# Gated cross-attention with skip path, then a LoRA feed-forward layer

A Trainium2 kernel in raw Bass, and a series of changes to it. Each change is traced through the code, then its result is given.

The first phase walks the batches with `batches(emit, eng)`: the engines compute energies, a softmax and the attention sum tile by tile, with operands split into F16 high and low parts, and the results are stored to a DRAM scratch. The second phase turns the weights block by block through the `w_stage` buffers, adds the LoRA product in the same PSUM bank, and keeps the split weights in `wh` and `wl`. Row tiles then pass through the four slots of `xring`: each is normalised into `u2`, transposed in 32x32 blocks into `turned(r)`, spread back into `u2` by 16 DMAs, split into `u2t`, multiplied into the four `ps_f` banks and stored. Within each block, order between engines and DMAs is set by explicit semaphores with counted thresholds.

## The inputs

The reference program's inputs, by name, type and shape:

~~~text
x: float32 [16, 256, 2048]
ctx_1024: float32 [16, 256, 512]
g_xattn: float32 [1]
g_ffn: float32 [1]
L0_xattn_Wq: float32 [256, 256]
L0_xattn_Wk: float32 [256, 256]
L0_xattn_Wv: float32 [256, 256]
L0_xattn_Wskip: float32 [256, 256]
L0_ffn_lora_A: float32 [8, 16, 2048]
L0_ffn_lora_B: float32 [8, 2048, 16]
L0_ffn_W: float32 [2048, 2048]
L0_ffn_bias: float32 [2048]
L0_ffn_lora_weights: float32 [8]
~~~

## The kernel

This version passes the check below. Parts that the changes do not touch are left out, as marked.

~~~python
from contextlib import ExitStack
import concourse.bass as bass
from concourse import mybir
F32 = mybir.dt.float32
F16 = mybir.dt.float16
U32 = mybir.dt.uint32
ALU = mybir.AluOpType
ACT = mybir.ActivationFunctionType
AX = mybir.AxisListType
RMAX = bass.bass_isa.ReduceOp.max
P = 128
EXPONENT = 0x7F800000
TINY = 1e-30
EPS = 1e-5
U_EXP = 10
P_EXP = 14
IN_EXP = 6
GV_EXP = -7
W_EXP = 14
LORA_SCALE = 2.0
def flamingo_kernel(nc, x, ctx_in, g_xattn, g_ffn, wq, wk, wv, wskip, lora_a, lora_b, w, bias,
                    lora_weights, out):
    B, C, N = x.shape
    M = ctx_in.shape[2]
    NADAPT, RANK, D = lora_a.shape
    O = w.shape[0]
    CT = C // P
    MT = M // P
    CH = 512
    NQ = N // CH
    TPC = CH // P
    TPB = N // P
    KT = D // P
    OC = O // CH
    ST = B * C // P
    XPB = CT * NQ
    assert CT == 2 and MT == 4 and NQ == 4 and TPC == 4 and NADAPT * RANK == P
    x1_dram = nc.dram_tensor("x1_scratch", [B, C, N], F32, kind="Internal").ap()
# ... lines 39 to 43 left out
    with ExitStack() as outer:
        def sem(name):
            return outer.enter_context(nc.semaphore(name))
        def keep(name, shape, dt):
            return outer.enter_context(nc.sbuf_tensor(name, shape, dt))
# ... lines 49 to 59 left out
        fscale = keep("fscale", [P, 1], F32)
        a_ffn = keep("a_ffn", [P, 1], F32)
        a_nat = xring[:, 1, :]
        w_stage = [t.rearrange("p (t d) -> p t d", t=4)
                   for t in (xring[:, 2, :], xring[:, 3, :], xring[:, 0, :], u2[:, :])]
        b_nat = u2[:, :].rearrange("p (t n r) -> p t n r", n=NADAPT, r=RANK)
        s_ident0 = sem("s_ident0")
        s_ident = sem("s_ident")
        s_lora_in = sem("s_lora_in")
        s_wstage = [sem(f"s_wstage{i}") for i in range(4)]
        def stage_of(blk):
            return blk % 4 if blk < 12 else blk % 2
        def load_w_block(eng, blk):
            oc, db = blk // 4, blk % 4
            src = w[oc * CH:(oc + 1) * CH, db * 512:(db + 1) * 512].rearrange("(t p) d -> p t d", p=P)
            eng.dma_start(w_stage[stage_of(blk)], src).then_inc(s_wstage[stage_of(blk)], 16)
        with ExitStack() as phase:
            def sb(name, shape, dt):
                return phase.enter_context(nc.sbuf_tensor(name, shape, dt))
            def ps(name):
                return phase.enter_context(nc.psum_tensor(name, [P, CH], F32))
# ... lines 81 to 186 left out
            SCANS = O * D // (P * 1024)
            SPB = SCANS // B
            assert SPB == 2
            w_pieces = w.rearrange("o (h d) -> (o h) d", d=1024).rearrange("(n p) d -> n p d", p=P)
            LAG = 7
            def piece(b, par, s, first):
                if first and s < LAG:
                    return None
                q, rest = divmod(s - LAG if s >= LAG else s - LAG + TPB, 2 * CT)
                return (b, par, q, rest // 2, rest % 2) if s >= LAG else (b - 1, 1 - par, q, rest // 2, rest % 2)
            GV = {9: 0, 10: 1, 11: 2, 12: 3}
            def batches(emit, eng):
                emit(0, 0, True, False)
                with eng.Fori(0, (B - 2) // 2) as i:
                    emit(2 * i + 1, 1, False, False)
                    emit(2 * i + 2, 0, False, False)
                emit(B - 1, (B - 1) % 2, False, True)
            with nc.Block() as block:
                @block.sync
                def _(sp):
                    def store_x1(b, par, q, ct, n):
                        sp.wait_ge(s_x1, n + 1)
                        sp.dma_start(x1_rows[b, :, ct, q * CH:(q + 1) * CH],
                                     xb[:, par, ct, q * CH:(q + 1) * CH]).then_inc(s_x1_stored[q], 16)
                    def load_x(b, par, q):
                        sp.dma_start(xb[:, par, :, q * CH:(q + 1) * CH], x_rows[b, :, :, q * CH:(q + 1) * CH]
                                     ).then_inc(s_x_in[par][q], 16)
                    for i, t in enumerate((wq, wk, wv, wskip)):
                        sp.dma_start(w_nat[:, i, :, :], t.rearrange("(t p) c -> p t c", p=P)
                                     ).then_inc(s_w_in[i // 2], 16)
                    sp.dma_start(ctxr[:, :, :], ctx_rows[0, :, :, :]).then_inc(s_ctx_in, 16)
                    sp.dma_start(gates[:, 0:1], g_xattn.rearrange("(a n) -> a n", a=1).to_broadcast([P, 1])
                                 ).then_inc(s_gates_in, 16)
                    sp.dma_start(gates[:, 1:2], g_ffn.rearrange("(a n) -> a n", a=1).to_broadcast([P, 1])
                                 ).then_inc(s_gates_in, 16)
                    for q in range(NQ):
                        load_x(0, 0, q)
                    sp.dma_start(biasg[:, :], bias.rearrange("(a n) -> a n", a=1).to_broadcast([P, O])
                                 ).then_inc(s_bias_in, 16)
                    def load_ffn_weights():
                        sp.dma_start(a_nat, lora_a.rearrange("n r d -> (n r) d")).then_inc(s_lora_in, 16)
                        for n in range(NADAPT):
                            sp.dma_start(coef[n * RANK:(n + 1) * RANK, :],
                                         lora_weights[n:n + 1].rearrange("(a n) -> a n", a=1).to_broadcast([RANK, 1])
                                         ).then_inc(s_lora_in, 16)
                        load_w_block(sp, 0)
                        load_w_block(sp, 1)
                        load_w_block(sp, 2)
                        for n in range(NADAPT):
                            sp.dma_start(b_nat[:, :, n, :], lora_b[n].rearrange("(p t) r -> p t r", p=P)
                                         ).then_inc(s_lora_in, 16)
                    def emit(b, par, first, last):
                        if not last:
                            sp.wait_ge(s_ctxl, b + 1)
                            sp.dma_start(ctxr[:, :, :], ctx_rows[b + 1, :, :, :]).then_inc(s_ctx_in, 16)
                        for q in range(NQ):
                            if not first and q >= 2:
                                for ct in range(CT):
                                    store_x1(b - 1, 1 - par, q, ct, XPB * (b - 1) + CT * q + ct)
                            if not last:
                                if not first:
                                    sp.wait_ge(s_x1_stored[q], 16 * CT * b)
                                load_x(b + 1, 1 - par, q)
                        if first:
                            load_ffn_weights()
                        for q in range(2):
                            for ct in range(CT):
                                store_x1(b, par, q, ct, XPB * b + CT * q + ct)
                    batches(emit, sp)
                    for q in (2, 3):
                        for ct in range(CT):
                            store_x1(B - 1, (B - 1) % 2, q, ct, XPB * (B - 1) + CT * q + ct)
                    for q in range(NQ):
                        sp.wait_ge(s_x1_stored[q], 16 * CT * B)
                @block.gpsimd
                def _(pool):
                    nc.gpsimd.memset(ident[:, :], 0.0).then_inc(s_ident0, 1)
                    nc.gpsimd.memset(minus_half[:, :], -0.5).then_inc(s_half, 1)
                    pool.wait_ge(s_ident0, 1)
                    nc.gpsimd.affine_select(out=ident[:, :], in_=ident[:, :], compare_op=ALU.not_equal, fill=1.0,
                                            base=0, pattern=[[-1, P]], channel_multiplier=1).then_inc(s_ident, 1)
                    def rstd_of(b, par):
                        pool.wait_ge(s_vare, b + 1)
                        nc.gpsimd.tensor_tensor(rstd[:, par, :], vare[:, :], minus_half[:, 0:CT],
                                                ALU.pow).then_inc(s_rstd, 1)
                    def u_low(b, q):
                        for ct in range(CT):
                            pool.wait_ge(s_uh, 8 * b + 2 * q + ct + 1)
                            cols = slice(q * CH, (q + 1) * CH)
                            nc.gpsimd.tensor_tensor(ul[:, ct, cols], u32[:, ct, :], uh[:, ct, cols],
                                                    ALU.subtract).then_inc(s_ul, 1)
                    def ctx_max(b):
                        pool.wait_ge(s_cmax, b + 1)
                        nc.gpsimd.tensor_tensor(idle_pool[:, :], minus_half[:, 0:1], minus_half[:, 1:2], ALU.add)
                        nc.gpsimd.partition_all_reduce(cmaxa[:, :], cmax[:, :], P, RMAX).then_inc(s_cmaxa, 1)
                    pool.wait_ge(s_half, 1)
                    ctx_max(0)
                    pool.wait_ge(s_wmax, 3)
                    nc.gpsimd.partition_all_reduce(wmaxa[:, :], wmax[:, :], P, RMAX).then_inc(s_wmaxa, 1)
                    rstd_of(0, 0)
                    u_low(0, 0)
                    u_low(0, 1)
                    pool.wait_ge(s_bias_in, 16)
                    pool.wait_ge(s_tanh, 1)
                    nc.gpsimd.tensor_scalar(biasg[:, :], biasg[:, :], tg[:, 1:2], None, ALU.mult).then_inc(s_biasg, 1)
                    def emit(b, par, first, last):
                        if not last:
                            ctx_max(b + 1)
                        u_low(b, 2)
                        u_low(b, 3)
                        if not last:
                            rstd_of(b + 1, 1 - par)
                            u_low(b + 1, 0)
                            u_low(b + 1, 1)
                    batches(emit, pool)
                    pool.wait_ge(s_fmax, 3)
                    nc.gpsimd.partition_all_reduce(fmaxa[:, :], fmax[:, :], P, RMAX).then_inc(s_fmaxa, 1)
                @block.scalar
                def _(act):
                    act.wait_ge(s_gates_in, 32)
                    nc.scalar.activation(tg[:, :], gates[:, :], ACT.Tanh).then_inc(s_tanh, 1)
                    def ctx_high(b):
                        act.wait_ge(s_csc, 4 * b + 4)
                        nc.scalar.activation(ctxh[:, :, :], ctxr[:, :, :], ACT.Copy,
                                             scale=cscale[:, 0:1]).then_inc(s_ctxh, 1)
                    def gv_high(b, par, k):
                        act.wait_ge(s_gv_ps, 4 * b + k + 1)
                        dst = gh[:, par, k, :] if k < 2 else \
                            vh[:, par, 2 * k - 4:2 * k - 2, :].rearrange("p t c -> p (t c)")
                        nc.scalar.activation(dst, ps_gv[k][:, :], ACT.Copy, scale=2.0 ** GV_EXP).then_inc(s_gvh, 1)
# ... lines 317 to 341 left out
                    def p_high(j, s):
                        act.wait_ge(s_t, j + 1)
                        nc.scalar.activation(pth[:, (s // TPC) % 2, :, (s % TPC) * P:(s % TPC + 1) * P],
                                             ps_t[s % 2][:, :].rearrange("p (t n) -> p t n", t=MT),
                                             ACT.Copy, scale=2.0 ** P_EXP).then_inc(s_pth, 1)
                    def p_normalise(j, s):
                        act.wait_ge(s_rinv, j + 1)
                        nc.scalar.activation(pf[:, s % 4, :], pf[:, s % 4, :], ACT.Copy,
                                             scale=rinv[:, s % 4:s % 4 + 1]).then_inc(s_pn, 1)
                    def load_piece(n, i):
                        act.dma_start(wscan[:, i, :], w_pieces[n, :, :]).then_inc(s_scan_in[i], 16)
# ... lines 353 to 361 left out
                    load_piece(0, 0)
                    def emit(b, par, first, last):
                        for s in range(TPB):
                            if not last and s - 1 in GV:
                                gv_high(b + 1, 1 - par, GV[s - 1])
                            exp_tile(b, par, s, first)
                            if not (first and s < 1):
                                p_normalise(TPB * b + s - 1, (s - 1) % TPB)
                            if not (first and s < 2):
                                p_high(TPB * b + s - 2, (s - 2) % TPB)
                            if s == 2:
                                u_high(b, 2, None if first else XPB * b - 2)
                            if s == 6:
                                u_high(b, 3, None if first else XPB * b)
                            if not last and s == 5:
                                ctx_high(b + 1)
                            if not last and s == 13:
                                u_high(b + 1, 0, XPB * b + 2)
                            if not last and s == 14:
                                u_high(b + 1, 1, XPB * b + 4)
                            if s in (4, 11):
                                scan(b, 0 if s == 4 else 1, last and s == 11)
# ... lines 384 to 388 left out
                def _(dve):
                    def stats_of(b, par, q, ct):
                        if ct == 0:
                            dve.wait_ge(s_x_in[par][q], 8 * (b - par) + 16)
                        nc.vector.bn_stats(stats[:, ct, q, :], xb[:, par, ct, q * CH:(q + 1) * CH]
                                           ).then_inc(s_stats, 1)
                    def aggregate(b, par):
# ... lines 396 to 402 left out
                        nc.vector.tensor_scalar(vare[:, :], mv[:, :, 1], EPS, 2.0 ** (-2 * U_EXP),
                                                ALU.add, ALU.mult).then_inc(s_vare, 1)
                    def normalise(b, par, q):
                        if q == 0:
                            dve.wait_ge(s_rstd, b + 1)
                            dve.wait_ge(s_mean, b + 1)
                        for ct in range(CT):
# ... lines 410 to 412 left out
                            nc.vector.tensor_scalar(u32[:, ct, :], xb[:, par, ct, q * CH:(q + 1) * CH],
                                                    mean[:, par, ct:ct + 1], rstd[:, par, ct:ct + 1],
                                                    ALU.subtract, ALU.mult).then_inc(s_u32, 1)
                    def ctx_absmax(b):
                        dve.wait_ge(s_ctx_in, 16 * (b + 1))
                        nc.vector.tensor_reduce(cmax[:, :], ctxr[:, :, :], AX.XY, ALU.max,
                                                apply_absolute_value=True).then_inc(s_cmax, 1)
                    def power_of_two(dst, rec, scale, src, exponent, sem_, base):
                        nc.vector.tensor_scalar(rec, src, TINY, None, ALU.max).then_inc(sem_, 1)
                        dve.wait_ge(sem_, base + 1)
                        nc.vector.tensor_scalar(dst.bitcast(U32), rec.bitcast(U32), EXPONENT, None,
# ... lines 424 to 426 left out
                        dve.wait_ge(sem_, base + 3)
                        nc.vector.tensor_scalar(scale, rec, 2.0 ** exponent, None, ALU.mult).then_inc(sem_, 1)
                    def ctx_scale(b, par):
                        dve.wait_ge(s_cmaxa, b + 1)
# ... lines 431 to 433 left out
                    def attention_scale(b, par):
                        dve.wait_ge(s_csc, 4 * b + 2)
                        nc.vector.tensor_tensor(a_att[:, par:par + 1], cpow[:, :], c_att[:, :], ALU.mult
                                                ).then_inc(s_a_att, 1)
                    def ctx_low(b):
                        dve.wait_ge(s_ctxh, b + 1)
                        dve.wait_ge(s_csc, 4 * b + 4)
                        nc.vector.scalar_tensor_tensor(
                            out=ctxl[:, :, :].rearrange("p t m -> p (t m)"), in0=ctxr[:, :, :].rearrange("p t m -> p (t m)"),
                            scalar=cscale[:, 0:1], in1=ctxh[:, :, :].rearrange("p t m -> p (t m)"),
                            op0=ALU.mult, op1=ALU.subtract).then_inc(s_ctxl, 1)
                    def gv_low(b, par, k):
                        dve.wait_ge(s_gvh, 4 * b + k + 1)
# ... lines 447 to 461 left out
                    def row_sum(j, s):
                        dve.wait_ge(s_exp, j + 1)
                        nc.vector.reciprocal(rinv[:, s % 4:s % 4 + 1], rsum[:, s % 4:s % 4 + 1]).then_inc(s_rinv, 1)
# ... lines 465 to 527 left out
                    def emit(b, par, first, last):
                        for s in range(TPB):
                            j = TPB * b + s
                            if s - 1 in GV:
                                if last:
                                    bt_quarter(GV[s - 1])
                                else:
                                    gv_low(b + 1, 1 - par, GV[s - 1])
                            row_max(b, par, s)
                            if not (first and s < 1):
                                row_sum(j - 1, (s - 1) % TPB)
                            if not (first and s < 3):
                                p_low(j - 3, (s - 3) % TPB)
                            if s > 0 and piece(b, par, s - 1, first):
                                add_piece(piece(b, par, s - 1, first))
                            elif s == 0 and not first:
                                add_piece(piece(b - 1, 1 - par, TPB - 1, False))
                            if s == 2:
                                normalise(b, par, 2)
                            if s == 6:
                                normalise(b, par, 3)
                            if not last:
                                if s == 2:
                                    ctx_absmax(b + 1)
                                if s == 4:
                                    ctx_scale(b + 1, 1 - par)
                                if s == 5:
                                    ctx_low(b + 1)
                                if s == LAG + 1:
                                    attention_scale(b + 1, 1 - par)
                                if s in STATS:
                                    stats_of(b + 1, 1 - par, STATS[s], 0)
                                    stats_of(b + 1, 1 - par, STATS[s], 1)
                                if s == 12:
                                    aggregate(b + 1, 1 - par)
                                if s == 13:
                                    normalise(b + 1, 1 - par, 0)
                                if s == 14:
                                    normalise(b + 1, 1 - par, 1)
                            elif s == 5:
                                dve.wait_ge(s_lora_in, 16 * (1 + 2 * NADAPT))
                                max_of_lora(0, a_nat)
                            elif s == 14:
                                dve.wait_ge(s_gv, 4 * B + 4)
                                max_of_lora(1, bt[:, :])
                            elif s == 15:
                                dve.wait_ge(s_scanned, SCANS)
                                nc.vector.tensor_reduce(fmax[:, 2:3], wabs[:, :], AX.X, ALU.max).then_inc(s_fmax, 1)
# ... lines 576 to 581 left out
                    def max_of_lora(i, t):
                        nc.vector.tensor_reduce(fmax[:, i:i + 1], t, AX.X, ALU.max,
                                                apply_absolute_value=True).then_inc(s_fmax, 1)
                    def ffn_scale():
# ... lines 586 to 592 left out
                        nc.vector.tensor_scalar(a_ffn[:, :], fpow[:, :], tg[:, 1:2], 2.0 ** (-U_EXP - W_EXP),
                                                ALU.mult, ALU.mult).then_inc(s_fsc, 1)
                    STATS = {3: 0, 6: 1, 9: 2, 11: 3}
                    batches(emit, dve)
# ... lines 597 to 604 left out
                @block.tensor
                def _(pe):
                    def split_product(dst, terms, finish):
                        ops = [(lo_l if k == 2 else hi_l, lo_r if k == 1 else hi_r)
# ... lines 609 to 611 left out
                        if finish is not None:
                            ins.then_inc(finish, 1)
                    pe.wait_ge(s_w_in[0], 32)
                    for k in range(CT):
                        for o in range(CT):
                            ins = nc.tensor.matmul(ps_wt[0][:, k * C:(k + 1) * C], w_nat[:, 1, o, k * P:(k + 1) * P],
                                                   w_nat[:, 0, o, :], start=o == 0, stop=o == CT - 1)
                    ins.then_inc(s_wt_ps, 1)
                    pe.wait_ge(s_ident, 1)
                    pe.wait_ge(s_w_in[1], 32)
                    for i in (1, 2):
                        for k in range(CT):
# ... lines 624 to 627 left out
                    def g_or_v(b, par, k):
                        if k == 0:
                            pe.wait_ge(s_ctxl, b + 1)
                        if k < 2:
                            rows = slice(k * P, (k + 1) * P)
# ... lines 633 to 641 left out
                    for k in range(4):
                        if k % 2 == 0:
                            pe.wait_ge(s_wtl, k // 2 + 1)
                        g_or_v(0, 0, k)
                    pe.wait_ge(s_wtl, 3)
                    def energy(b, par, s, first):
                        j = TPB * b + s
                        if s % TPC == 0:
                            pe.wait_ge(s_ul, 8 * b + 2 * (s // TPC) + 2)
                        if s == 0:
                            pe.wait_ge(s_gv, 4 * b + 2)
                        if not (first and s < 2):
                            pe.wait_ge(s_exp, j - 1)
                        split_product(ps_e[s % 2][:, :],
                                      [((uh[:, k, s * P:(s + 1) * P], ul[:, k, s * P:(s + 1) * P]),
                                        (gh[:, par, k, :], gl[:, par, k, :])) for k in range(CT)], s_energy)
                    def transpose_p(j, s):
                        pe.wait_ge(s_pn, j + 1)
                        if not (isinstance(j, int) and j < 2):
                            pe.wait_ge(s_ptl, j - 1)
                        for mt in range(MT):
                            ins = nc.tensor.transpose(ps_t[s % 2][:, mt * P:(mt + 1) * P],
                                                      pf[:, s % 4, mt * P:(mt + 1) * P], ident[:, :])
                        ins.then_inc(s_t, 1)
                    def transpose_lora_b(k):
                        if k == 0:
                            pe.wait_ge(s_lora_in, 16 * (1 + 2 * NADAPT))
                        for t in range(4):
                            ins = nc.tensor.transpose(ps_gv[k][:, t * P:(t + 1) * P],
# ... lines 671 to 673 left out
                    def sum_piece(what, first):
# ... lines 675 to 679 left out
                        if q == 0 and first:
                            pe.wait_ge(s_gv, k + 1)
                        elif q == 1:
                            pe.wait_ge(s_gv, 4 * (b + 1) + k + 1)
                        else:
                            pe.wait_ge(s_x1 if is_att else s_skip_add, n - 1)
                        if not is_att:
                            split_product(ps_s[ct][:, :],
# ... lines 688 to 690 left out
                        if ct == 0:
                            pe.wait_ge(s_ptl, TPB * b + TPC * (q + 1))
                            if q == 0:
                                pe.wait_ge(s_gv, 4 * b + 4)
                        split_product(ps_a[ct][:, :],
                                      [((vh[:, par, m, rows], vl[:, par, m, rows]),
                                        (pth[:, q % 2, m, :], ptl[:, q % 2, m, :])) for m in range(MT)], s_att)
                    def emit(b, par, first, last):
                        for s in range(TPB):
                            energy(b, par, s, first)
                            if s in GV:
                                k = GV[s]
                                pe.wait_ge(s_x1 if k % 2 else s_skip_add, XPB * b + k // 2 + 1)
                                if last:
                                    transpose_lora_b(k)
                                else:
                                    g_or_v(b + 1, 1 - par, k)
                            if piece(b, par, s, first):
                                sum_piece(piece(b, par, s, first), first)
                            if not (first and s < 2):
                                transpose_p(TPB * b + s - 2, (s - 2) % TPB)
# ... lines 712 to 716 left out
        with ExitStack() as phase:
            def sb(name, shape, dt):
                return phase.enter_context(nc.sbuf_tensor(name, shape, dt))
            def ps(name):
                return phase.enter_context(nc.psum_tensor(name, [P, CH], F32))
            wh = sb("wh", [P, OC * KT, CH], F16)
            wl = sb("wl", [P, OC * KT, CH], F16)
            u2t = sb("u2t", [P, 2, 2, KT, P], F16)
            stats2 = sb("stats2", [P, 4, 6], F32)
            mv2 = sb("mv2", [P, 2], F32)
            vare2 = sb("vare2", [P, 1], F32)
            rstd2 = sb("rstd2", [P, 1], F32)
            GROUPS = P // 32
            ps_w = [ps(f"ps_w{i}") for i in range(4)]
            ps_f = [ps(f"ps_f{i}") for i in range(OC)]
            def turned(r):
                return u2t[:, r % 2, :, :, :].rearrange("p h t n -> p (h t n)").bitcast(F32)
            s_unit = sem("s_unit")
            s_wh = sem("s_wh")
            s_wl = sem("s_wl")
            s_row_in = [sem(f"s_row_in{i}") for i in range(4)]
            s_out_stored = sem("s_out_stored")
            s_stats2 = sem("s_stats2")
            s_aggr2 = sem("s_aggr2")
            s_vare2 = sem("s_vare2")
# ... lines 742 to 745 left out
            s_spread = sem("s_spread")
            s_u2h = sem("s_u2h")
            s_u2l = sem("s_u2l")
            s_f = sem("s_f")
            s_out = sem("s_out")
            def rows_part(k):
                return u2[:, :].rearrange("p (j t n) -> p t j n", j=GROUPS, t=KT)[:, 4 * k:4 * k + 4, :, :]
            def split_part(r, lo, k):
                return u2t[:, r % 2, lo, 4 * k:4 * k + 4, :].rearrange("p t (j n) -> p t j n", j=GROUPS)
            ROWS_AT = {10: 0, 11: 1, 12: 2, 13: 3}
            def row_tiles(emit, eng):
                for r in range(4):
                    emit(r, 0, r, r == 0, False)
                with eng.Fori(1, ST // 4 - 1) as i:
                    for r in range(4):
                        emit(4 * i + r, i, r, False, False)
                for r in range(4):
                    emit(ST - 4 + r, ST // 4 - 1, r, False, r == 3)
            with nc.Block() as block:
                @block.sync
                def _(sp):
                    def load_row(i, r):
                        sp.dma_start(xring[:, r, :], x1_tiles[i, :, :]).then_inc(s_row_in[r], 16)
                    def spread(i, r):
                        sp.wait_ge(s_turned, i + 1)
                        for j in range(GROUPS):
                            for g in range(GROUPS):
                                sp.dma_start(u2[g * 32:(g + 1) * 32, j * CH:(j + 1) * CH],
                                             turned(r)[j * 32:(j + 1) * 32, g * CH:(g + 1) * CH]
                                             ).then_inc(s_spread, 16)
                    load_w_block(sp, 3)
                    for blk in range(4, 16):
                        if blk == 15:
                            spread(0, 0)
                        if blk == 14:
                            sp.wait_ge(s_unit, 4 * 11)
                            load_row(0, 0)
                        sp.wait_ge(s_unit, 4 * (blk - 1 if blk >= 14 else blk - 3))
                        load_w_block(sp, blk)
                    sp.wait_ge(s_unit, OC * KT)
                    load_row(1, 1)
                    load_row(2, 2)
                    def emit(i, f, r, first, last):
                        if not (isinstance(i, int) and i + 3 >= ST):
                            if not first:
                                sp.wait_ge(s_out_stored, 16 * i)
                            load_row(i + 3, (r + 3) % 4)
                        if not last:
                            spread(i + 1, r + 1)
                        if last:
                            for oc in range(OC):
                                sp.wait_ge(s_out, OC * i + oc + 1)
                                sp.dma_start(out_tiles[i, :, oc * CH:(oc + 1) * CH],
                                             xring[:, r, oc * CH:(oc + 1) * CH]).then_inc(s_out_stored, 16)
                        else:
                            sp.wait_ge(s_out, OC * (i + 1))
                            sp.dma_start(out_tiles[i, :, :], xring[:, r, :]).then_inc(s_out_stored, 16)
                    row_tiles(emit, sp)
                    sp.wait_ge(s_out_stored, 16 * (ST - 1 + OC))
                @block.gpsimd
                def _(pool):
                    def prepare(i, r):
                        pool.wait_ge(s_vare2, i + 1)
                        nc.gpsimd.tensor_tensor(rstd2[:, :], vare2[:, :], minus_half[:, 0:1],
                                                ALU.pow).then_inc(s_rstd2, 1)
                        pool.wait_ge(s_u2, i + 1)
                        nc.gpsimd.tensor_tensor(xring[:, r, :], xring[:, r, :], biasg[:, :],
                                                ALU.add).then_inc(s_xbias, 1)
                    def emit(i, f, r, first, last):
                        if not last:
                            prepare(i + 1, (r + 1) % 4)
                    prepare(0, 0)
                    row_tiles(emit, pool)
                @block.scalar
                def _(act):
                    def w_high(oc, kt):
                        act.wait_ge(s_unit, KT * oc + kt + 1)
                        nc.scalar.activation(wh[:, bass.ds(KT * oc + kt, 1), :], ps_w[kt % 4][:, None, :],
                                             ACT.Copy, scale=fscale[:, 0:1]).then_inc(s_wh, 1)
                    def u2_high(i, r, ks):
                        for k in ks:
                            if k == 0:
                                act.wait_ge(s_spread, 16 * GROUPS * GROUPS * (i + 1))
                            nc.scalar.activation(split_part(r, 0, k), rows_part(k), ACT.Copy).then_inc(s_u2h, 1)
                    def emit(i, f, r, first, last):
                        if not last:
                            u2_high(i + 1, r + 1, range(4))
                    with act.Fori(0, OC - 1) as oc:
                        for kt in range(KT):
                            w_high(oc, kt)
                    for kt in range(KT):
                        w_high(OC - 1, kt)
                        if kt in ROWS_AT:
                            u2_high(0, 0, [ROWS_AT[kt]])
                    row_tiles(emit, act)
                @block.vector
                def _(dve):
                    def row_stats(i, f, r, qs):
                        if qs[0] == 0:
                            dve.wait_ge(s_row_in[r], 16 * (f + 1))
                        for q in qs:
                            nc.vector.bn_stats(stats2[:, q, :], xring[:, r, q * CH:(q + 1) * CH]).then_inc(s_stats2, 1)
                    def row_aggregate(i):
                        dve.wait_ge(s_stats2, 4 * (i + 1))
                        nc.vector.tensor_copy(idle_dve[:, :], minus_half[:, 0:1])
                        nc.vector.bn_aggr(mv2[:, :], stats2[:, :, :].rearrange("p q s -> p (q s)")).then_inc(s_aggr2, 1)
                        dve.wait_ge(s_aggr2, i + 1)
                        nc.vector.tensor_scalar(vare2[:, :], mv2[:, 1:2], EPS, 2.0 ** (-2 * U_EXP),
                                                ALU.add, ALU.mult).then_inc(s_vare2, 1)
                    def row_normalise(i, r):
                        dve.wait_ge(s_rstd2, i + 1)
                        if isinstance(i, int) and i == 0:
                            dve.wait_ge(s_unit, KT * (OC - 1))
                        else:
                            dve.wait_ge(s_u2l, 4 * i)
                        nc.vector.tensor_scalar(
                            u2[:, :].rearrange("p (g t a) -> p t g a", g=GROUPS, t=KT),
                            xring[:, r, :].rearrange("p (t g a) -> p t g a", g=GROUPS, t=KT),
                            mv2[:, 0:1], rstd2[:, 0:1], ALU.subtract, ALU.mult).then_inc(s_u2, 1)
                        dve.wait_ge(s_u2, i + 1)
                        if not (isinstance(i, int) and i < 2):
                            dve.wait_ge(s_f, OC * (i - 1))
                        nc.vector.transpose(turned(r), u2[:, :]).then_inc(s_turned, 1)
                    def u2_low(i, r, ks):
                        for k in ks:
                            dve.wait_ge(s_u2h, 4 * i + k + 1)
                            nc.vector.tensor_tensor(split_part(r, 1, k), rows_part(k), split_part(r, 0, k),
                                                    ALU.subtract).then_inc(s_u2l, 1)
                    def finish(i, r, oc):
                        dve.wait_ge(s_f, OC * i + oc + 1)
                        if oc == 0:
                            dve.wait_ge(s_xbias, i + 1)
                        o = xring[:, r, oc * CH:(oc + 1) * CH]
                        nc.vector.scalar_tensor_tensor(out=o, in0=ps_f[oc][:, :], scalar=a_ffn[:, 0:1], in1=o,
                                                       op0=ALU.mult, op1=ALU.add).then_inc(s_out, 1)
                    def w_low(oc, kt):
                        dve.wait_ge(s_wh, KT * oc + kt + 1)
                        n = bass.ds(KT * oc + kt, 1)
                        nc.vector.scalar_tensor_tensor(
                            out=wl[:, n, :], in0=ps_w[kt % 4][:, None, :], scalar=fscale[:, 0:1],
                            in1=wh[:, n, :], op0=ALU.mult, op1=ALU.subtract).then_inc(s_wl, 1)
                    with dve.Fori(0, OC - 1) as oc:
                        for kt in range(KT):
                            w_low(oc, kt)
                    for kt in range(KT):
                        w_low(OC - 1, kt)
                        if kt < 2:
                            row_stats(0, 0, 0, (2 * kt, 2 * kt + 1))
                        if kt == 2:
                            row_aggregate(0)
                        if kt == 3:
                            row_normalise(0, 0)
                        if kt in ROWS_AT:
                            u2_low(0, 0, [ROWS_AT[kt]])
                    def emit(i, f, r, first, last):
                        if not last:
                            row_stats(i + 1, f + (1 if r == 3 else 0), (r + 1) % 4, range(4))
                            row_aggregate(i + 1)
                            row_normalise(i + 1, (r + 1) % 4)
                        finish(i, r, 0)
                        if not last:
                            u2_low(i + 1, r + 1, (0, 1))
                        finish(i, r, 1)
                        if not last:
                            u2_low(i + 1, r + 1, (2, 3))
                        finish(i, r, 2)
                        finish(i, r, 3)
                    row_tiles(emit, dve)
                @block.tensor
                def _(pe):
                    def unit(oc, kt):
                        stage = stage_of(4 * (OC - 1) + kt // 4) if isinstance(oc, int) and oc == OC - 1 else kt // 4
                        if kt % 4 == 0:
                            if isinstance(oc, int) and oc == OC - 1:
                                pe.wait_ge(s_wstage[stage], 16 * (OC + kt // 8))
                            else:
                                pe.wait_ge(s_wstage[stage], 16 * (oc + 1))
                        if not (isinstance(oc, int) and oc == 0 and kt < 4):
                            pe.wait_ge(s_wl, KT * oc + kt - 3)
                        for t in range(4):
                            nc.tensor.matmul(ps_w[kt % 4][:, t * P:(t + 1) * P],
                                             w_stage[stage][:, t, (kt % 4) * P:(kt % 4 + 1) * P],
                                             ident[:, :], is_transpose=True, start=t == 0, stop=False)
                        nc.tensor.matmul(ps_w[kt % 4][:, :], a_nat[:, kt * P:(kt + 1) * P],
                                         bt[:, bass.ds(CH * oc, CH)], start=False, stop=True).then_inc(s_unit, 1)
                    for kt in range(KT):
                        unit(0, kt)
                    with pe.Fori(1, OC - 1) as oc:
                        for kt in range(KT):
                            unit(oc, kt)
                    def product(i, r, oc):
                        if oc == 0:
                            pe.wait_ge(s_u2l, 4 * (i + 1))
                        if isinstance(i, int) and i == 0:
                            pe.wait_ge(s_wl, KT * (oc + 1))
                        if not (isinstance(i, int) and i == 0):
                            pe.wait_ge(s_out, OC * (i - 1) + oc + 1)
                        for kt in range(KT):
                            hi, lo = u2t[:, r % 2, 0, kt, :], u2t[:, r % 2, 1, kt, :]
                            n = oc * KT + kt
                            nc.tensor.matmul(ps_f[oc][:, :], hi, wh[:, n, :], start=kt == 0, stop=False)
                            nc.tensor.matmul(ps_f[oc][:, :], hi, wl[:, n, :], start=False, stop=False)
                            ins = nc.tensor.matmul(ps_f[oc][:, :], lo, wh[:, n, :], start=False,
                                                   stop=kt == KT - 1)
                        ins.then_inc(s_f, 1)
                    for kt in range(KT):
                        unit(OC - 1, kt)
                    def emit(i, f, r, first, last):
                        for oc in range(OC):
                            product(i, r, oc)
                    row_tiles(emit, pe)
_INS = ["x", "ctx_1024", "g_xattn", "g_ffn", "L0_xattn_Wq", "L0_xattn_Wk", "L0_xattn_Wv", "L0_xattn_Wskip",
        "L0_ffn_lora_A", "L0_ffn_lora_B", "L0_ffn_W", "L0_ffn_bias", "L0_ffn_lora_weights"]
def kernel(**inputs):
# ... lines 960 to 965 left out
    for name in _INS:
        a = _np.ascontiguousarray(inputs[name])
        arrays[f"in_{name}"] = a
        args.append(nc.dram_tensor(f"in_{name}", a.shape, _mybir.dt.from_np(a.dtype), kind="ExternalInput").ap())
    args.append(nc.dram_tensor("out_0", inputs["x"].shape, _mybir.dt.float32, kind="ExternalOutput").ap())
# ... lines 971 to 974 left out
~~~

## The check

Each version is built for the chip and then run in the instruction-level simulator with its race detector on. The run must end, and the outputs must be finite and agree with the reference within bounds. A version can fail by a data race (a PSUM bank conflict among them), a semaphore race, a deadlock, NaN or inf, wrong values, a read of memory that it has not written, or a refusal by the build. The simulator fills memory that was never written with NaN and refuses most reads of bytes that still belong to an earlier tile.

## Change 1, to the kernel above

~~~diff
--- before.py
+++ after.py
@@ -66,9 +66,9 @@
         s_ident0 = sem("s_ident0")
         s_ident = sem("s_ident")
         s_lora_in = sem("s_lora_in")
-        s_wstage = [sem(f"s_wstage{i}") for i in range(4)]
+        s_wstage = [sem(f"s_wstage{i}") for i in range(5)]
         def stage_of(blk):
-            return blk % 4 if blk < 12 else blk % 2
+            return blk % 4 if blk < 12 else (0, 1, 4, 0)[blk - 12]
         def load_w_block(eng, blk):
             oc, db = blk // 4, blk % 4
             src = w[oc * CH:(oc + 1) * CH, db * 512:(db + 1) * 512].rearrange("(t p) d -> p t d", p=P)
@@ -729,6 +729,8 @@
             GROUPS = P // 32
             ps_w = [ps(f"ps_w{i}") for i in range(4)]
             ps_f = [ps(f"ps_f{i}") for i in range(OC)]
+            w_stage.append(u2t[:, 1, :, :, :].rearrange("p h t n -> p (h t n)").bitcast(F32)
+                           .rearrange("p (t d) -> p t d", t=4))
             def turned(r):
                 return u2t[:, r % 2, :, :, :].rearrange("p h t n -> p (h t n)").bitcast(F32)
             s_unit = sem("s_unit")
@@ -774,14 +776,15 @@
                                              turned(r)[j * 32:(j + 1) * 32, g * CH:(g + 1) * CH]
                                              ).then_inc(s_spread, 16)
                     load_w_block(sp, 3)
-                    for blk in range(4, 16):
-                        if blk == 15:
-                            spread(0, 0)
-                        if blk == 14:
-                            sp.wait_ge(s_unit, 4 * 11)
-                            load_row(0, 0)
-                        sp.wait_ge(s_unit, 4 * (blk - 1 if blk >= 14 else blk - 3))
+                    load_w_block(sp, 14)
+                    for blk in range(4, 14):
+                        sp.wait_ge(s_unit, 4 * (blk - 3))
                         load_w_block(sp, blk)
+                    sp.wait_ge(s_unit, 4 * 11)
+                    load_row(0, 0)
+                    sp.wait_ge(s_unit, 4 * 13)
+                    load_w_block(sp, 15)
+                    spread(0, 0)
                     sp.wait_ge(s_unit, OC * KT)
                     load_row(1, 1)
                     load_row(2, 2)
@@ -917,7 +920,7 @@
                         stage = stage_of(4 * (OC - 1) + kt // 4) if isinstance(oc, int) and oc == OC - 1 else kt // 4
                         if kt % 4 == 0:
                             if isinstance(oc, int) and oc == OC - 1:
-                                pe.wait_ge(s_wstage[stage], 16 * (OC + kt // 8))
+                                pe.wait_ge(s_wstage[stage], 16 * {12: 4, 13: 4, 14: 1, 15: 5}[12 + kt // 4])
                             else:
                                 pe.wait_ge(s_wstage[stage], 16 * (oc + 1))
                         if not (isinstance(oc, int) and oc == 0 and kt < 4):
~~~

The change adds a fifth weight stage over `u2t[:, 1]` for block 14, loads that block early, stages block 15 in `xring[:, 2]`, and issues `spread(0, 0)` after the last block load. Two things are to be checked: whether `unit` has finished reading block 14 from `u2t[:, 1]` before `turned(1)` is written, and whether the `s_wstage` thresholds in `unit` match the loads made into each stage.

`turned(1)` is the F32 view of `u2t[:, 1]`, the bytes that hold block 14. `unit` reads them at `kt` 8 to 11 of the last pass, units 57 to 60 of 64. The first write of `turned(1)` is `nc.vector.transpose` in `row_normalise(1, 1)`. Ahead of it the vector engine waits on `s_row_in[1]` in `row_stats`, and SP issues `load_row(1, 1)` only after `sp.wait_ge(s_unit, OC * KT)`, which is 64. Each unit's closing matmul adds one and matmuls complete in program order, so every read of block 14 is over. Row 0 uses `u2t[:, 0]`.

Stage 0 receives blocks 0, 4, 8, 12 and 15, stage 1 receives 1, 5, 9 and 13, and stage 4 receives 14 alone. The last pass waits for 64, 64, 16 and 80: each is the count once that very block has landed. Block 12 is issued at `s_unit` 36, after block 8's units, and block 15 at 52, after block 12's. `spread(0, 0)` stands behind block 15, so its wait on `s_turned` holds back no load that `unit` needs.

Verdict: it passes the check.

Result: the version passed the check.

## Change 2, on top of change 1

~~~diff
--- before.py
+++ after.py
@@ -754,7 +754,7 @@
                 return u2[:, :].rearrange("p (j t n) -> p t j n", j=GROUPS, t=KT)[:, 4 * k:4 * k + 4, :, :]
             def split_part(r, lo, k):
                 return u2t[:, r % 2, lo, 4 * k:4 * k + 4, :].rearrange("p t (j n) -> p t j n", j=GROUPS)
-            ROWS_AT = {10: 0, 11: 1, 12: 2, 13: 3}
+            ROWS_AT = {12: 0, 13: 1, 14: 2, 15: 3}
             def row_tiles(emit, eng):
                 for r in range(4):
                     emit(r, 0, r, r == 0, False)
@@ -769,9 +769,11 @@
                     def load_row(i, r):
                         sp.dma_start(xring[:, r, :], x1_tiles[i, :, :]).then_inc(s_row_in[r], 16)
                     def spread(i, r):
-                        sp.wait_ge(s_turned, i + 1)
-                        for j in range(GROUPS):
-                            for g in range(GROUPS):
+                        early = [(0, 0), (0, 1), (1, 0), (1, 1)]
+                        for half in range(2):
+                            sp.wait_ge(s_turned, 2 * i + half + 1)
+                            for j, g in [(j, g) for j in range(GROUPS) for g in range(GROUPS)
+                                         if ((j, g) in early) == (half == 0)]:
                                 sp.dma_start(u2[g * 32:(g + 1) * 32, j * CH:(j + 1) * CH],
                                              turned(r)[j * 32:(j + 1) * 32, g * CH:(g + 1) * CH]
                                              ).then_inc(s_spread, 16)
@@ -865,10 +867,14 @@
                             u2[:, :].rearrange("p (g t a) -> p t g a", g=GROUPS, t=KT),
                             xring[:, r, :].rearrange("p (t g a) -> p t g a", g=GROUPS, t=KT),
                             mv2[:, 0:1], rstd2[:, 0:1], ALU.subtract, ALU.mult).then_inc(s_u2, 1)
-                        dve.wait_ge(s_u2, i + 1)
-                        if not (isinstance(i, int) and i < 2):
+                    def row_turn(i, r, halves):
+                        if halves[0] == 0:
+                            dve.wait_ge(s_u2, i + 1)
+                        if halves[0] == 0 and not (isinstance(i, int) and i < 2):
                             dve.wait_ge(s_f, OC * (i - 1))
-                        nc.vector.transpose(turned(r), u2[:, :]).then_inc(s_turned, 1)
+                        for h in halves:
+                            half = slice(h * D // 2, (h + 1) * D // 2)
+                            nc.vector.transpose(turned(r)[:, half], u2[:, half]).then_inc(s_turned, 1)
                     def u2_low(i, r, ks):
                         for k in ks:
                             dve.wait_ge(s_u2h, 4 * i + k + 1)
@@ -898,6 +904,8 @@
                             row_aggregate(0)
                         if kt == 3:
                             row_normalise(0, 0)
+                        if kt in (4, 6):
+                            row_turn(0, 0, (kt // 2 - 2,))
                         if kt in ROWS_AT:
                             u2_low(0, 0, [ROWS_AT[kt]])
                     def emit(i, f, r, first, last):
@@ -905,6 +913,7 @@
                             row_stats(i + 1, f + (1 if r == 3 else 0), (r + 1) % 4, range(4))
                             row_aggregate(i + 1)
                             row_normalise(i + 1, (r + 1) % 4)
+                            row_turn(i + 1, r + 1, (0, 1))
                         finish(i, r, 0)
                         if not last:
                             u2_low(i + 1, r + 1, (0, 1))
~~~

The change splits the transpose of each row tile into two column halves in `row_turn`, lets `spread` start four transfers after the first half, and moves `ROWS_AT` later. Two things are to be checked: whether each `spread` transfer writes only `u2` columns already transposed and reads only finished `turned(r)` columns, and whether the waits on `s_turned` and `s_spread` can all be met in engine order.

`row_turn` reads `u2[:, half]` and writes `turned(r)[:, half]`, columns 0 to 1023 for half 0 and 1024 to 2047 for half 1, with one increment of `s_turned` each. A transfer writes `u2` columns from `j * CH` and reads `turned(r)` columns from `g * CH`. In `early` both `j` and `g` are 0 or 1, so those four transfers touch only columns below 1024 on both sides, which half 0 has read and written. The other twelve wait for `2 * i + 2`, when both halves are done.

Sixteen transfers add 256, the `16 * GROUPS * GROUPS` that `u2_high` expects per row. For row 0 the turns come at `kt` 4 and 6 with half indices 0 and 1, and need units up to 55, from blocks 12 and 13. SP reaches `spread(0, 0)` after `s_unit` 52 and block 15's load. The scalar engine asks for `s_spread` first at `kt` 12, while the last unit needs `s_wl` 60, given by `w_low` at `kt` 11. Later, `row_turn(i + 1, ...)` waits for the products of row `i - 1`, which need `finish` of row `i - 2`, earlier on the same engine.

Verdict: it passes the check.

Result: the version passed the check.

## Change 3, on top of change 1

~~~diff
--- before.py
+++ after.py
@@ -66,9 +66,9 @@
         s_ident0 = sem("s_ident0")
         s_ident = sem("s_ident")
         s_lora_in = sem("s_lora_in")
-        s_wstage = [sem(f"s_wstage{i}") for i in range(5)]
+        s_wstage = [sem(f"s_wstage{i}") for i in range(4)]
         def stage_of(blk):
-            return blk % 4 if blk < 12 else (0, 1, 4, 0)[blk - 12]
+            return blk % 4 if blk < 12 else blk % 2
         def load_w_block(eng, blk):
             oc, db = blk // 4, blk % 4
             src = w[oc * CH:(oc + 1) * CH, db * 512:(db + 1) * 512].rearrange("(t p) d -> p t d", p=P)
~~~

The change returns `s_wstage` to four semaphores and lets `stage_of` place blocks 12 to 15 by `blk % 2`, keeping the present load order and `unit` thresholds. Two things are to be checked: whether the loads of block 15 into `xring[:, 3]` and block 14 into `xring[:, 2]` come after the earlier blocks there are read, and whether each `s_wstage` threshold in `unit` identifies the block read.

Stage 0 is `xring[:, 2]` and stage 1 is `xring[:, 3]`; with `blk % 2` block 14 goes to stage 0 and block 15 to stage 1. In the second phase SP issues `load_w_block(sp, 3)` and at once `load_w_block(sp, 14)`; its first `sp.wait_ge(s_unit, 4 * (blk - 3))` comes after both. PE starts with units 1 to 4, which wait for `s_wstage[0]` at 16 and read block 0 from `xring[:, 2]`. No wait places those reads before the DMA write of block 14 into the same bytes, so weights can be overwritten while they are being transposed: a data race. Block 15 has a second one, because `s_unit` 52 covers block 12 while block 13, in `xring[:, 3]`, is read until unit 56. Ten block loads stand between the two, so block 14 is met first.

Stage 0 now counts blocks 0, 14, 4, 8 and 12 in issue order. The 32 meant for block 4 is reached by blocks 0 and 14, and the 16 meant for block 14 by block 0 alone, so these thresholds no longer name their blocks either.

Verdict: it fails with a data race.

Result: the version failed with a data race.

~~~text
RaceCondition: Single-core race (core 0)
WRITE(xring) without proper synchronization with prior op READ(xring) which is PE instruction #5469, but this WRITE is only synchronized with PE instructions through #5468. The current op is SDMA packets on HWDGE queue of SP (qSPDynamicHW) engines 0,1,2,3,4,5,6,7,8,9,10,11,12,13,14,15 (#236 on engine 0).
Prior Instruction I-5755 :  PE Matmult wait:S[s_wstage0]>=16 out=[dt.float32@ps_w0_set:[[512, 128], [1, 128]]] in=[dt.float32@ident_set:[[128, 128], [1, 128]], dt.float32@xring_set+4096:[[8192, 128], [1, 128]]] start_tensor_calc=True stop_tensor_calc=False is_transpose=True tile_size=(128, 128) tile_position=(0, 0) 
[cut]
~~~

## Change 4, on top of change 2

~~~diff
--- before.py
+++ after.py
@@ -754,7 +754,7 @@
                 return u2[:, :].rearrange("p (j t n) -> p t j n", j=GROUPS, t=KT)[:, 4 * k:4 * k + 4, :, :]
             def split_part(r, lo, k):
                 return u2t[:, r % 2, lo, 4 * k:4 * k + 4, :].rearrange("p t (j n) -> p t j n", j=GROUPS)
-            ROWS_AT = {12: 0, 13: 1, 14: 2, 15: 3}
+            ROWS_AT = {13: (0,), 14: (1,), 15: (2, 3)}
             def row_tiles(emit, eng):
                 for r in range(4):
                     emit(r, 0, r, r == 0, False)
@@ -769,11 +769,10 @@
                     def load_row(i, r):
                         sp.dma_start(xring[:, r, :], x1_tiles[i, :, :]).then_inc(s_row_in[r], 16)
                     def spread(i, r):
-                        early = [(0, 0), (0, 1), (1, 0), (1, 1)]
-                        for half in range(2):
-                            sp.wait_ge(s_turned, 2 * i + half + 1)
-                            for j, g in [(j, g) for j in range(GROUPS) for g in range(GROUPS)
-                                         if ((j, g) in early) == (half == 0)]:
+                        for g in range(GROUPS):
+                            if g % 2 == 0:
+                                sp.wait_ge(s_turned, 2 * i + g // 2 + 1)
+                            for j in range(GROUPS):
                                 sp.dma_start(u2[g * 32:(g + 1) * 32, j * CH:(j + 1) * CH],
                                              turned(r)[j * 32:(j + 1) * 32, g * CH:(g + 1) * CH]
                                              ).then_inc(s_spread, 16)
@@ -841,7 +840,7 @@
                     for kt in range(KT):
                         w_high(OC - 1, kt)
                         if kt in ROWS_AT:
-                            u2_high(0, 0, [ROWS_AT[kt]])
+                            u2_high(0, 0, ROWS_AT[kt])
                     row_tiles(emit, act)
                 @block.vector
                 def _(dve):
@@ -900,14 +899,14 @@
                         w_low(OC - 1, kt)
                         if kt < 2:
                             row_stats(0, 0, 0, (2 * kt, 2 * kt + 1))
+                        if kt == 1:
+                            row_aggregate(0)
                         if kt == 2:
-                            row_aggregate(0)
-                        if kt == 3:
                             row_normalise(0, 0)
-                        if kt in (4, 6):
-                            row_turn(0, 0, (kt // 2 - 2,))
+                        if kt in (3, 5):
+                            row_turn(0, 0, (kt // 2 - 1,))
                         if kt in ROWS_AT:
-                            u2_low(0, 0, [ROWS_AT[kt]])
+                            u2_low(0, 0, ROWS_AT[kt])
                     def emit(i, f, r, first, last):
                         if not last:
                             row_stats(i + 1, f + (1 if r == 3 else 0), (r + 1) % 4, range(4))
~~~

The change orders the `spread` transfers by `g`, with a wait on `s_turned` before each pair of groups, and shifts the first row tile's steps and `ROWS_AT` in the last weight pass. Two things are to be checked: whether row 0's statistics, normalisation and `row_turn` calls keep their order and half indices, and whether `row_turn` has read each `u2` column before `spread` writes it.

In the last weight pass `row_stats` takes quarters 0 and 1 at `kt` 0 and quarters 2 and 3 at `kt` 1, and the line for `row_aggregate(0)` follows it at `kt` 1. `row_normalise(0, 0)` comes at `kt` 2. The expression `kt // 2 - 1` gives 0 at `kt` 3 and 1 at `kt` 5, so the halves keep their order and indices, and `ROWS_AT` still covers parts 0 to 3 on both engines.

`spread` waits for `s_turned` at `2 * i + 1` before `g` 0 and at `2 * i + 2` before `g` 2. Under the first wait only half 0 is sure to be done: `u2` columns 0 to 1023 have been read. The inner loop then runs `j` from 0 to 3, and the destination columns start at `j * CH`. The source columns for `g` 0 are finished, but the transfer with `g` 0 and `j` 2 writes `u2[0:32, 1024:1536]`. For row 0 the transpose of half 1, issued by `row_turn` at `kt` 5, reads columns 1024 to 2047 on all partitions, and SP has not waited for it. The DMA write and the vector read of the same `u2` bytes are unordered: a data race.

Verdict: it fails with a data race.

Result: the version failed with a data race.

~~~text
RaceCondition: Single-core race (core 0)
WRITE(u2) without proper synchronization with prior op READ(u2) which is DVE instruction #1899, but this WRITE is only synchronized with DVE instructions through #1896. The current op is SDMA packets on HWDGE queue of SP (qSPDynamicHW) engines 0,1,2,3,4,5,6,7,8,9,10,11,12,13,14,15 (#251 on engine 0).
Prior Instruction I-5310 : DVE StreamTranspose out=[dt.float32@u2t_set+1024:[[4096, 128], [1, 1024]]] in=[dt.float32@u2_set+1024:[[2048, 128], [1, 1024]]]  update:S[s_turned]++1
Current Instruction I-4372 :  SP DMACopy out=[dt.float32@u2_set+1024:[[2048, 32], [1, 512]]] in=[dt.float32@u2t_set+262144:[[4096, 32], [1, 512]]] queue=qSPDynamicHW mode=Copy oob_is_err=True cce_op=AluOpType.bypass single_packet=False ant_dge_precooked=False  update:S[s_spread]+=16
~~~

## Change 5, on top of change 2

~~~diff
--- before.py
+++ after.py
@@ -221,22 +221,23 @@
                                  ).then_inc(s_gates_in, 16)
                     for q in range(NQ):
                         load_x(0, 0, q)
-                    sp.dma_start(biasg[:, :], bias.rearrange("(a n) -> a n", a=1).to_broadcast([P, O])
-                                 ).then_inc(s_bias_in, 16)
                     def load_ffn_weights():
                         sp.dma_start(a_nat, lora_a.rearrange("n r d -> (n r) d")).then_inc(s_lora_in, 16)
                         for n in range(NADAPT):
                             sp.dma_start(coef[n * RANK:(n + 1) * RANK, :],
                                          lora_weights[n:n + 1].rearrange("(a n) -> a n", a=1).to_broadcast([RANK, 1])
                                          ).then_inc(s_lora_in, 16)
-                        load_w_block(sp, 0)
-                        load_w_block(sp, 1)
-                        load_w_block(sp, 2)
                         for n in range(NADAPT):
                             sp.dma_start(b_nat[:, :, n, :], lora_b[n].rearrange("(p t) r -> p t r", p=P)
                                          ).then_inc(s_lora_in, 16)
+                        for blk in range(3):
+                            load_w_block(sp, blk)
+                        sp.dma_start(biasg[:, :], bias.rearrange("(a n) -> a n", a=1).to_broadcast([P, O])
+                                     ).then_inc(s_bias_in, 16)
                     def emit(b, par, first, last):
-                        if not last:
+                        if last:
+                            load_ffn_weights()
+                        else:
                             sp.wait_ge(s_ctxl, b + 1)
                             sp.dma_start(ctxr[:, :, :], ctx_rows[b + 1, :, :, :]).then_inc(s_ctx_in, 16)
                         for q in range(NQ):
@@ -247,8 +248,6 @@
                                 if not first:
                                     sp.wait_ge(s_x1_stored[q], 16 * CT * b)
                                 load_x(b + 1, 1 - par, q)
-                        if first:
-                            load_ffn_weights()
                         for q in range(2):
                             for ct in range(CT):
                                 store_x1(b, par, q, ct, XPB * b + CT * q + ct)
@@ -286,9 +285,6 @@
                     rstd_of(0, 0)
                     u_low(0, 0)
                     u_low(0, 1)
-                    pool.wait_ge(s_bias_in, 16)
-                    pool.wait_ge(s_tanh, 1)
-                    nc.gpsimd.tensor_scalar(biasg[:, :], biasg[:, :], tg[:, 1:2], None, ALU.mult).then_inc(s_biasg, 1)
                     def emit(b, par, first, last):
                         if not last:
                             ctx_max(b + 1)
@@ -299,6 +295,9 @@
                             u_low(b + 1, 0)
                             u_low(b + 1, 1)
                     batches(emit, pool)
+                    pool.wait_ge(s_bias_in, 16)
+                    pool.wait_ge(s_tanh, 1)
+                    nc.gpsimd.tensor_scalar(biasg[:, :], biasg[:, :], tg[:, 1:2], None, ALU.mult).then_inc(s_biasg, 1)
                     pool.wait_ge(s_fmax, 3)
                     nc.gpsimd.partition_all_reduce(fmaxa[:, :], fmax[:, :], P, RMAX).then_inc(s_fmaxa, 1)
                 @block.scalar
@@ -754,7 +753,7 @@
                 return u2[:, :].rearrange("p (j t n) -> p t j n", j=GROUPS, t=KT)[:, 4 * k:4 * k + 4, :, :]
             def split_part(r, lo, k):
                 return u2t[:, r % 2, lo, 4 * k:4 * k + 4, :].rearrange("p t (j n) -> p t j n", j=GROUPS)
-            ROWS_AT = {12: 0, 13: 1, 14: 2, 15: 3}
+            ROWS_AT = {13: (0,), 14: (1,), 15: (2, 3)}
             def row_tiles(emit, eng):
                 for r in range(4):
                     emit(r, 0, r, r == 0, False)
@@ -841,7 +840,7 @@
                     for kt in range(KT):
                         w_high(OC - 1, kt)
                         if kt in ROWS_AT:
-                            u2_high(0, 0, [ROWS_AT[kt]])
+                            u2_high(0, 0, ROWS_AT[kt])
                     row_tiles(emit, act)
                 @block.vector
                 def _(dve):
@@ -900,14 +899,14 @@
                         w_low(OC - 1, kt)
                         if kt < 2:
                             row_stats(0, 0, 0, (2 * kt, 2 * kt + 1))
+                        if kt == 1:
+                            row_aggregate(0)
                         if kt == 2:
-                            row_aggregate(0)
-                        if kt == 3:
                             row_normalise(0, 0)
-                        if kt in (4, 6):
-                            row_turn(0, 0, (kt // 2 - 2,))
+                        if kt in (3, 5):
+                            row_turn(0, 0, (kt // 2 - 1,))
                         if kt in ROWS_AT:
-                            u2_low(0, 0, [ROWS_AT[kt]])
+                            u2_low(0, 0, ROWS_AT[kt])
                     def emit(i, f, r, first, last):
                         if not last:
                             row_stats(i + 1, f + (1 if r == 3 else 0), (r + 1) % 4, range(4))
~~~

The change moves `load_ffn_weights` and the bias load to the last batch, moves the `biasg` scaling after `batches`, and shifts the first row tile's steps. Two things are to be checked: whether every consumer of `a_nat`, `b_nat`, `coef` and `biasg` still waits for their later arrival, and whether the waits on `s_lora_in`, `s_bias_in` and `s_fmax` can all be met without a cycle.

All loads of `a_nat`, `coef` and `b_nat` add to `s_lora_in`, 16 each, and the call is made once, so the full count stays `16 * (1 + 2 * NADAPT)`. The vector engine waits for that full count at `s` 5 of the last batch, before `max_of_lora(0, a_nat)` and before `bt_quarter` at `s` 10 to 13; `transpose_lora_b` waits for it at `k` 0. Pool scales `biasg` after `s_bias_in` 16 and `s_tanh` 1. `prepare` reads it later on Pool, in the second block, so the elementwise reader follows the writer.

In the last `emit` SP issues `load_ffn_weights()` ahead of every wait there, so the vector wait at `s` 5 depends only on those loads and on work of earlier batches. Pool meets `s_bias_in` after its last `u_low`, with nothing of the batches left to supply. `s_fmax` gets its three increments at `s` 5, 14 and 15, none of which needs `biasg`. Row 0's aggregate, normalisation and turns move one `kt` earlier, with half indices 0 and 1 at `kt` 3 and 5, and the first `s_spread` wait moves to `kt` 13.

Verdict: it passes the check.

Result: the version passed the check.

## Change 6, on top of change 2

~~~diff
--- before.py
+++ after.py
@@ -221,8 +221,6 @@
                                  ).then_inc(s_gates_in, 16)
                     for q in range(NQ):
                         load_x(0, 0, q)
-                    sp.dma_start(biasg[:, :], bias.rearrange("(a n) -> a n", a=1).to_broadcast([P, O])
-                                 ).then_inc(s_bias_in, 16)
                     def load_ffn_weights():
                         sp.dma_start(a_nat, lora_a.rearrange("n r d -> (n r) d")).then_inc(s_lora_in, 16)
                         for n in range(NADAPT):
@@ -235,8 +233,14 @@
                         for n in range(NADAPT):
                             sp.dma_start(b_nat[:, :, n, :], lora_b[n].rearrange("(p t) r -> p t r", p=P)
                                          ).then_inc(s_lora_in, 16)
+                        for blk in range(3):
+                            load_w_block(sp, blk)
+                        sp.dma_start(biasg[:, :], bias.rearrange("(a n) -> a n", a=1).to_broadcast([P, O])
+                                     ).then_inc(s_bias_in, 16)
                     def emit(b, par, first, last):
-                        if not last:
+                        if last:
+                            load_ffn_weights()
+                        else:
                             sp.wait_ge(s_ctxl, b + 1)
                             sp.dma_start(ctxr[:, :, :], ctx_rows[b + 1, :, :, :]).then_inc(s_ctx_in, 16)
                         for q in range(NQ):
@@ -247,8 +251,6 @@
                                 if not first:
                                     sp.wait_ge(s_x1_stored[q], 16 * CT * b)
                                 load_x(b + 1, 1 - par, q)
-                        if first:
-                            load_ffn_weights()
                         for q in range(2):
                             for ct in range(CT):
                                 store_x1(b, par, q, ct, XPB * b + CT * q + ct)
@@ -286,9 +288,6 @@
                     rstd_of(0, 0)
                     u_low(0, 0)
                     u_low(0, 1)
-                    pool.wait_ge(s_bias_in, 16)
-                    pool.wait_ge(s_tanh, 1)
-                    nc.gpsimd.tensor_scalar(biasg[:, :], biasg[:, :], tg[:, 1:2], None, ALU.mult).then_inc(s_biasg, 1)
                     def emit(b, par, first, last):
                         if not last:
                             ctx_max(b + 1)
@@ -299,6 +298,9 @@
                             u_low(b + 1, 0)
                             u_low(b + 1, 1)
                     batches(emit, pool)
+                    pool.wait_ge(s_bias_in, 16)
+                    pool.wait_ge(s_tanh, 1)
+                    nc.gpsimd.tensor_scalar(biasg[:, :], biasg[:, :], tg[:, 1:2], None, ALU.mult).then_inc(s_biasg, 1)
                     pool.wait_ge(s_fmax, 3)
                     nc.gpsimd.partition_all_reduce(fmaxa[:, :], fmax[:, :], P, RMAX).then_inc(s_fmaxa, 1)
                 @block.scalar
@@ -754,7 +756,7 @@
                 return u2[:, :].rearrange("p (j t n) -> p t j n", j=GROUPS, t=KT)[:, 4 * k:4 * k + 4, :, :]
             def split_part(r, lo, k):
                 return u2t[:, r % 2, lo, 4 * k:4 * k + 4, :].rearrange("p t (j n) -> p t j n", j=GROUPS)
-            ROWS_AT = {12: 0, 13: 1, 14: 2, 15: 3}
+            ROWS_AT = {13: (0,), 14: (1,), 15: (2, 3)}
             def row_tiles(emit, eng):
                 for r in range(4):
                     emit(r, 0, r, r == 0, False)
@@ -841,7 +843,7 @@
                     for kt in range(KT):
                         w_high(OC - 1, kt)
                         if kt in ROWS_AT:
-                            u2_high(0, 0, [ROWS_AT[kt]])
+                            u2_high(0, 0, ROWS_AT[kt])
                     row_tiles(emit, act)
                 @block.vector
                 def _(dve):
@@ -900,14 +902,14 @@
                         w_low(OC - 1, kt)
                         if kt < 2:
                             row_stats(0, 0, 0, (2 * kt, 2 * kt + 1))
+                        if kt == 1:
+                            row_aggregate(0)
                         if kt == 2:
-                            row_aggregate(0)
-                        if kt == 3:
                             row_normalise(0, 0)
-                        if kt in (4, 6):
-                            row_turn(0, 0, (kt // 2 - 2,))
+                        if kt in (3, 5):
+                            row_turn(0, 0, (kt // 2 - 1,))
                         if kt in ROWS_AT:
-                            u2_low(0, 0, [ROWS_AT[kt]])
+                            u2_low(0, 0, ROWS_AT[kt])
                     def emit(i, f, r, first, last):
                         if not last:
                             row_stats(i + 1, f + (1 if r == 3 else 0), (r + 1) % 4, range(4))
~~~

The change calls `load_ffn_weights` in the last batch, adds a loop over three weight blocks and the bias load to it, moves the `biasg` scaling after `batches`, and shifts the first row tile's steps. Two things are to be checked: whether `biasg` is loaded and scaled before `prepare` reads it, and whether the increments of `s_wstage` from all block loads agree with the thresholds in `unit`.

The bias load now ends `load_ffn_weights`, which SP calls once, first in its last `emit`. Pool waits for `s_bias_in` 16 and `s_tanh` 1 after `batches(emit, pool)` and scales `biasg` there. `prepare` reads `biasg` on Pool in the second block, so load, scaling and read stand in order.

The body of `load_ffn_weights` keeps `load_w_block(sp, 0)` to `load_w_block(sp, 2)`, and after the `b_nat` loads `for blk in range(3):` issues the same three blocks again. Block 0 is thus written twice to `xring[:, 2]`, and no wait on `s_wstage[0]` stands between the two DMAs. The Trainium skill's "DMA: Bandwidth & Descriptors" states that a later DMA on one queue can finish its write before an earlier one, so the two writes are unordered: a data race. The bytes are equal, so that overlap alone would not spoil a chip's data. The counts would: `s_wstage[0]` reaches 32 from block 0 alone, the threshold `unit(1, 0)` takes for block 4. That fault lies in the second block; the double write is met first, in the last batch.

Verdict: it fails with a data race.

Result: the version failed with a data race.

~~~text
RaceCondition: Single-core race (core 0)
WRITE(xring) without proper synchronization with prior op WRITE(xring) that updates s_wstage0 to 16, but this WRITE only waited on s_wstage0 >= 0. Both are SDMA packets (numbered per (queue, engine) ring, over the whole run, in the order their producers registered them): prior is packets on HWDGE queue of SP (qSPDynamicHW) engines 0,1,2,3,4,5,6,7,8,9,10,11,12,13,14,15 (#211 on engine 0); current is packets on HWDGE queue of SP (qSPDynamicHW) engines 0,1,2,3,4,5,6,7,8,9,10,11,12,13,14,15 (#222 on engine 0): same ring (engine 0), but no packet from #211 up to (not including) #222 carries DMB or  [cut]
[cut]
~~~

## Change 7, on top of change 1

~~~diff
--- before.py
+++ after.py
@@ -879,7 +879,7 @@
                         if oc == 0:
                             dve.wait_ge(s_xbias, i + 1)
                         o = xring[:, r, oc * CH:(oc + 1) * CH]
-                        nc.vector.scalar_tensor_tensor(out=o, in0=ps_f[oc][:, :], scalar=a_ffn[:, 0:1], in1=o,
+                        nc.vector.scalar_tensor_tensor(out=o, in0=ps_f[oc % 2][:, :], scalar=a_ffn[:, 0:1], in1=o,
                                                        op0=ALU.mult, op1=ALU.add).then_inc(s_out, 1)
                     def w_low(oc, kt):
                         dve.wait_ge(s_wh, KT * oc + kt + 1)
~~~

The change makes `finish` read its product from `ps_f[oc % 2]` in place of `ps_f[oc]`. Two things are to be checked: whether the `ps_f` bank that `finish` reads holds the result of `product` for the same `oc`, and whether the `s_out` wait in `product` keeps the next row's matmuls out of a bank until its last read by `finish`.

`product` writes `ps_f[oc][:, :]` for `oc` 0 to 3 and adds one to `s_f` per product. `finish(i, r, 2)` waits for `s_f` at `4 * i + 3` but now reads `ps_f[0]`, and `finish(i, r, 3)` reads `ps_f[1]`. The banks read for output columns 1024 to 2047 hold the products of `oc` 0 and 1, so those values are wrong as well. A wrong value shows only when outputs are compared, after the run; the order of accesses is tested while it runs.

For row 1, `product` with `oc` 0 waits for `s_u2l` 8 and for `s_out` at `OC * (i - 1) + oc + 1`, which is 1. The vector engine's `emit` for row 0 runs `finish` 0, `u2_low` parts 0 and 1, `finish` 1, `u2_low` parts 2 and 3, then `finish` 2. Both PE waits are met once `u2_low` part 3 completes, directly before `finish(0, 0, 2)` reads `ps_f[0]`. PE's first matmul then writes bank `ps_f[0]` with nothing placing it after that read. The Trainium skill's "PSUM — Partial Sum Buffer" says such accesses collide without arbitration: a data race.

Verdict: it fails with a data race.

Result: the version failed with a data race.

~~~text
PsumBankConflict: PSUM bank conflict (core 0): PE WRITE(ps_f0) and the earlier DVE READ(ps_f0) both use PSUM bank 4, partitions 0-31, and nothing orders them: the earlier instruction is DVE instruction #1928 and engine PE is only synchronized with DVE instructions through #1927. Two engines may not access one 2048-byte PSUM bank within the same 32-partition quadrant at the same time, reads included and whether or not their bytes overlap (here partitions 0-127 on DVE and 0-127 on PE): the bank is one single-ported RAM per partition and the hardware does not arbitrate. On trn2 the NEFF runs to completion and NRT reports TRAINIUM_NC_ERROR_TYPE_PSUM_COLLISION (NRT_EXEC_COMPLETED_WITH_ERR, code 1004), a colliding read can return corrupted data and a colliding Activation or DVE write is mostly dropped; measured for every pairing of a PE write, an Activation read or write and a DVE read or write in one block, clean across quadrants and across banks. Order the two with a semaphore wait, or put them on different banks. (neuron-cc's scheduler fences such pairs, in a pass concourse does not run; Tile serializes the accesses to each PSUM bank.)
[cut]
~~~
